# A change to a kernel

A Trainium2 kernel in raw Bass. Each change is traced through the code before it is run; then its result is given, and at the end why.

## The inputs

The reference program's inputs, by name, type and shape:

~~~text
r_ds_input: float32 [2048, 13]
r_sp_input: int32 [2048, 26]
L0_rec_emb_tables: float32 [26, 12500, 32]
L0_rec_lin_tables: float32 [26, 12500, 1]
L0_rec_lin_w: float32 [1, 13]
L0_rec_lin_b: float32 [1]
L0_rec_w1: float32 [256, 45]
L0_rec_b1: float32 [256]
L0_rec_w2: float32 [128, 256]
L0_rec_b2: float32 [128]
L0_rec_fw: float32 [1, 128]
L0_rec_fb: float32 [1]
~~~

## The kernel

This version passes the check below.

~~~python
import concourse.bass as bass
from concourse import mybir
from contextlib import ExitStack
def build_deep_fm(nc, dense, sparse, cols, table, tabs, w1x, w2t, b2c, fwc, wlx, out):
    fp32 = mybir.dt.float32
    bf16 = mybir.dt.bfloat16
    i32 = mybir.dt.int32
    ALU = mybir.AluOpType
    ACT = mybir.ActivationFunctionType
    AX = mybir.AxisListType
    P = 128
    B, DS = dense.shape
    F = sparse.shape[1]
    CATS = table.shape[0] // F
    W = table.shape[1]
    E = W - 1
    H1 = w1x.shape[1]
    H2 = w2t.shape[1]
    HC = H1 // P
    TILES = B // P
    X = w1x.shape[0]
    MMF = tabs.shape[0]
    GF = F - MMF
    TW = tabs.shape[2]
    J = P // E
    HIS = TW // W
    CHUNKS = HIS // J
    TB = 4
    BLOCKS = TILES // TB
    N = TB * P
    LO_BITS = 7
    J_BITS = 2
    GROUP = 5
    GROUPS = CHUNKS // GROUP
    SUB, HI = range(2)
    assert J == 1 << J_BITS and P == 1 << LO_BITS and CHUNKS % GROUP == 0 and MMF == 4
    codes_dram = nc.dram_tensor("codes_dram", (2, MMF * TILES, P), bf16).ap()
    ctx = ExitStack()
    with ctx:
        def sb(name, shape, dt=fp32):
            return ctx.enter_context(nc.sbuf_tensor(name, shape, dt))
        def pb(name, shape, dt=fp32):
            return ctx.enter_context(nc.psum_tensor(name, shape, dt))
        def sem(name):
            return ctx.enter_context(nc.semaphore(name))
        idx_raw = sb("idx_raw", [P, TILES * F], i32)
        idx_low = sb("idx_low", [P, TILES * F], i32)
        idx_wrap = sb("idx_wrap", [P, TILES * F], i32)
        field_base = sb("field_base", [P, TILES, F], i32)
        row_idx = sb("row_idx", [P, TILES * F], i32)
        idx_now = [sb(f"idx_now{k}", [P, GF], i32) for k in range(TB)]
        rows = [sb(f"rows{k}", [P, GF * W]) for k in range(TB)]
        squares = sb("squares", [P, GF * E])
        g_sum = sb("g_sum", [P, TB, W])
        g_sq = sb("g_sq", [P, TB, E])
        CR = MMF * TILES
        col_raw = sb("col_raw", [CR, P], i32)
        col_low = sb("col_low", [CR, P], i32)
        col_wrap = sb("col_wrap", [CR, P], i32)
        col_clip = sb("col_clip", [CR, P], i32)
        col_bits = sb("col_bits", [CR, 2, P], i32)
        col_code = sb("col_code", [CR, 2, P], bf16)
        codes = [sb(f"codes{n}", [P, 2, N], bf16) for n in range(MMF)]
        mm_clip = sb("mm_clip", [P, MMF, TILES], i32)
        lo_i = sb("lo_i", [P, MMF * TILES], i32)
        chunk_i = sb("chunk_i", [P, MMF * TILES], i32)
        lo_of = sb("lo_of", [P, MMF * TILES])
        chunk_of = sb("chunk_of", [P, MMF * TILES])
        column_i = sb("column_i", [P, P], i32)
        column = sb("column", [P, P], bf16)
        ident_bf = sb("ident_bf", [P, P], bf16)
        whereT = sb("whereT", [P, 2, N], bf16)
        part_i = sb("part_i", [P, 1], i32)
        sub_i = sb("sub_i", [P, 1], i32)
        part_id = sb("part_id", [P, 1])
        sub_id = sb("sub_id", [P, 1])
        stage = [sb(f"stage{k}", [P, TW]) for k in range(2)]
        part = [[sb(f"part{s}_{n}", [P, TW], bf16) for n in range(MMF)] for s in range(3)]
        gates = sb("gates", [P, CHUNKS + 1, N], bf16)
        picked_emb = sb("picked_emb", [P, N])
        picked_lin = sb("picked_lin", [HIS, N])
        picked_sq = sb("picked_sq", [P, N])
        emb_acc = sb("emb_acc", [P, N])
        lin_acc = sb("lin_acc", [HIS, N])
        sq_acc = sb("sq_acc", [P, N])
        dense_sb = sb("dense_sb", [P, TILES * DS])
        sum_all = sb("sum_all", [P, TB, W])
        sq_all = sb("sq_all", [P, TB, E])
        half_sq = sb("half_sq", [P, TB, E])
        x = sb("x", [P, TB, P])
        xT = sb("xT", [X, N])
        h1 = sb("h1", [P, HC, N])
        h2 = sb("h2", [P, N])
        y = sb("y", [P, TILES])
        ident = sb("ident", [P, P])
        fold = sb("fold", [P, E])
        ones = sb("ones", [P, 1])
        w1_sb = sb("w1_sb", [X, H1])
        w2_sb = sb("w2_sb", [P, HC, H2])
        b2_sb = sb("b2_sb", [H2, 1])
        fw_sb = sb("fw_sb", [H2, 1])
        wl_sb = sb("wl_sb", [X, 1])
        cand = [pb(f"cand{k}", [P, N]) for k in range(2)]
        lin_cand = pb("lin_cand", [P, N])
        where = [pb(f"where{k}", [P, 2 * N], bf16) for k in range(2)]
        small_ps = pb("small_ps", [P, N])
        xh_ps = pb("xh_ps", [P, N])
        h1_ps = [pb("h1_ps0", [P, N]), small_ps]
        sum_ps = small_ps[:, 0:TB * W].rearrange("p (i w) -> p i w", w=W)
        sq_ps = small_ps[:, TB * W:TB * (W + E)].rearrange("p (i e) -> p i e", e=E)
        y_ps = small_ps[:, TB * (W + E):TB * (W + E + 1)]
        idx_in = sem("idx_in")
        cols_in = sem("cols_in")
        dense_in = sem("dense_in")
        weights_in = sem("weights_in")
        stage_in = [sem(f"stage_in{k}") for k in range(2)]
        codes_out = sem("codes_out")
        codes_in = [sem(f"codes_in{n}") for n in range(MMF)]
        base_made = sem("base_made")
        ident_made = sem("ident_made")
        idx_step = sem("idx_step")
        col_step = sem("col_step")
        id_step = sem("id_step")
        idx_set = sem("idx_set")
        consts_made = sem("consts_made")
        part0_made = sem("part0_made")
        rest1_made = sem("rest1_made")
        part1_made = sem("part1_made")
        part2_made = sem("part2_made")
        gathered = [sem(f"gathered{k}") for k in range(TB)]
        squared = sem("squared")
        reduced = sem("reduced")
        mm_step = sem("mm_step")
        whereT_made = sem("whereT_made")
        where_made = sem("where_made")
        gates_made = sem("gates_made")
        gates_free = sem("gates_free")
        emb_picked = sem("emb_picked")
        cand_free = sem("cand_free")
        picked_squared = sem("picked_squared")
        summed = sem("summed")
        folded = sem("folded")
        totals = sem("totals")
        half_made = sem("half_made")
        x_made = sem("x_made")
        xT_done = sem("xT_done")
        xT_copied = sem("xT_copied")
        h1_done = sem("h1_done")
        h1_made = sem("h1_made")
        h2_done = sem("h2_done")
        h2_made = sem("h2_made")
        y_done = sem("y_done")
        y_made = sem("y_made")
        stored = sem("stored")
        block = ctx.enter_context(nc.Block())
        @block.sync
        def _(sp):
            sp.dma_start(idx_raw[:, :], sparse.rearrange("(p t) f -> p (t f)", p=P)).then_inc(idx_in, 16)
            sp.dma_start(col_raw[:, :], cols).then_inc(cols_in, 16)
            sp.dma_start(dense_sb[:, :], dense.rearrange("(p t) d -> p (t d)", p=P)).then_inc(dense_in, 16)
            sp.wait_ge(col_step, 8)
            sp.dma_start(codes_dram.rearrange("q r p -> r q p"), col_code[:, :, :]).then_inc(codes_out, 16)
            sp.wait_ge(codes_out, 16)
            def load_codes(b, n):
                src = codes_dram[:, bass.ds(b * TB + n * TILES, TB), :].rearrange("q t p -> q (t p)")
                sp.dma_start(codes[n][:, :, :], src.unsqueeze(0).broadcast_to([P, 2, N])).then_inc(codes_in[n], 16)
            for n in range(MMF):
                load_codes(0, n)
            sp.dma_start(w1_sb[:, :], w1x).then_inc(weights_in, 16)
            sp.dma_start(w2_sb[:, :, :], w2t.rearrange("(c p) n -> p c n", p=P)).then_inc(weights_in, 16)
            sp.dma_start(b2_sb[:, :], b2c).then_inc(weights_in, 16)
            sp.dma_start(fw_sb[:, :], fwc).then_inc(weights_in, 16)
            sp.dma_start(wl_sb[:, :], wlx).then_inc(weights_in, 16)
            with sp.Fori(1, BLOCKS) as b:
                for n in range(MMF):
                    sp.wait_ge(cand_free, b * MMF + (n - MMF + 3))
                    load_codes(b, n)
            sp.wait_ge(y_made, BLOCKS)
            sp.dma_start(out.rearrange("(p t) o -> p (t o)", p=P), y[:, :]).then_inc(stored, 16)
            sp.wait_ge(stored, 16)
        @block.gpsimd
        def _(pool):
            pool.iota(field_base[:, :, :], pattern=[[0, TILES], [CATS, F]], base=0,
                      channel_multiplier=0).then_inc(base_made, 1)
            pool.iota(part_i[:, :], pattern=[[0, 1]], base=0, channel_multiplier=1).then_inc(base_made, 1)
            pool.iota(column_i[:, :], pattern=[[1, P]], base=0, channel_multiplier=0).then_inc(base_made, 1)
            pool.memset(ident[:, :], 0.0).then_inc(ident_made, 1)
            pool.wait_ge(ident_made, 1)
            pool.affine_select(out=ident[:, :], in_=ident[:, :], compare_op=ALU.not_equal, fill=1.0,
                               base=0, pattern=[[-1, P]], channel_multiplier=1).then_inc(ident_made, 1)
            with pool.Fori(0, BLOCKS) as b:
                for k in range(TB):
                    pool.wait_ge(idx_set, b * TB + (k + 1))
                    pool.nop(nofuse=True)
                    for f in range(GF):
                        pool.indirect_dma_start(
                            out=rows[k][:, f * W:(f + 1) * W], out_offset=None,
                            in_=table[:, :],
                            in_offset=bass.IndirectOffsetOnAxis(ap=idx_now[k][:, f:f + 1], axis=0),
                        ).then_inc(gathered[k], 16)
        @block.vector
        def _(dve):
            dve.wait_ge(idx_in, 16)
            nc.vector.tensor_scalar(idx_low[:, :], idx_raw[:, :], CATS - 1, None, ALU.min).then_inc(idx_step, 1)
            dve.wait_ge(idx_step, 1)
            nc.vector.tensor_scalar(idx_wrap[:, :], idx_low[:, :], 0, CATS, ALU.is_lt, ALU.mult).then_inc(idx_step, 1)
            dve.wait_ge(idx_step, 2)
            nc.vector.tensor_tensor(idx_wrap[:, :], idx_low[:, :], idx_wrap[:, :], ALU.add).then_inc(idx_step, 1)
            dve.wait_ge(idx_step, 3)
            dve.wait_ge(base_made, 3)
            nc.vector.scalar_tensor_tensor(
                row_idx[:, :], idx_wrap[:, :], 0, field_base[:, :, :].rearrange("p t f -> p (t f)"),
                ALU.max, ALU.add).then_inc(idx_step, 1)
            dve.wait_ge(idx_step, 4)
            for k in range(TB):
                nc.vector.tensor_copy(idx_now[k][:, :], row_idx[:, k * F + MMF:(k + 1) * F]).then_inc(idx_set, 1)
            dve.wait_ge(cols_in, 16)
            nc.vector.tensor_scalar(col_low[:, :], col_raw[:, :], CATS - 1, None, ALU.min).then_inc(col_step, 1)
            dve.wait_ge(col_step, 1)
            nc.vector.tensor_scalar(col_wrap[:, :], col_low[:, :], 0, CATS, ALU.is_lt, ALU.mult).then_inc(col_step, 1)
            dve.wait_ge(col_step, 2)
            nc.vector.tensor_tensor(col_wrap[:, :], col_low[:, :], col_wrap[:, :], ALU.add).then_inc(col_step, 1)
            dve.wait_ge(col_step, 3)
            nc.vector.tensor_scalar(col_clip[:, :], col_wrap[:, :], 0, None, ALU.max).then_inc(col_step, 1)
            dve.wait_ge(col_step, 4)
            nc.vector.tensor_scalar(col_bits[:, SUB, :], col_clip[:, :], LO_BITS, J - 1,
                                    ALU.arith_shift_right, ALU.bitwise_and).then_inc(col_step, 1)
            nc.vector.tensor_scalar(col_bits[:, HI, :], col_clip[:, :], LO_BITS, None,
                                    ALU.arith_shift_right).then_inc(col_step, 1)
            dve.wait_ge(col_step, 6)
            for q in (SUB, HI):
                nc.vector.tensor_copy(col_code[:, q, :], col_bits[:, q, :]).then_inc(col_step, 1)
            nc.vector.tensor_scalar(mm_clip[:, :, :], idx_wrap[:, :].rearrange("p (t f) -> p f t", f=F)[:, 0:MMF, :],
                                    0, None, ALU.max).then_inc(mm_step, 1)
            dve.wait_ge(mm_step, 1)
            mm_flat = mm_clip[:, :, :].rearrange("p n t -> p (n t)")
            nc.vector.tensor_scalar(lo_i[:, :], mm_flat, P - 1, None, ALU.bitwise_and).then_inc(mm_step, 1)
            nc.vector.tensor_scalar(chunk_i[:, :], mm_flat, LO_BITS + J_BITS, None,
                                    ALU.arith_shift_right).then_inc(mm_step, 1)
            dve.wait_ge(mm_step, 3)
            nc.vector.tensor_copy(lo_of[:, :], lo_i[:, :]).then_inc(mm_step, 1)
            nc.vector.tensor_scalar(chunk_of[:, :], chunk_i[:, :], 1, None, ALU.add).then_inc(mm_step, 1)
            nc.vector.tensor_copy(column[:, :], column_i[:, :]).then_inc(mm_step, 1)
            dve.wait_ge(ident_made, 2)
            nc.vector.tensor_copy(ident_bf[:, :], ident[:, :]).then_inc(consts_made, 1)
            nc.vector.tensor_scalar(sub_i[:, :], part_i[:, :], E.bit_length() - 1, None,
                                    ALU.arith_shift_right).then_inc(id_step, 1)
            nc.vector.tensor_copy(part_id[:, :], part_i[:, :]).then_inc(consts_made, 1)
            dve.wait_ge(id_step, 1)
            nc.vector.tensor_copy(sub_id[:, :], sub_i[:, :]).then_inc(consts_made, 1)
            nc.vector.tensor_reduce(fold[:, :], ident[:, :].rearrange("p (j e) -> p e j", j=J), AX.X,
                                    ALU.add).then_inc(consts_made, 1)
            nc.vector.memset(ones[:, :], 1.0).then_inc(consts_made, 1)
            nc.vector.memset(x[:, :, :], 1.0).then_inc(consts_made, 1)
            nc.vector.memset(picked_sq[:, 0:1], 0.0).then_inc(cand_free, 2)
            nc.vector.memset(picked_sq[:, 1:2], 0.0).then_inc(gates_free, GROUPS)
            def rest1(n):
                dve.wait_ge(part0_made, n + 1)
                nc.vector.tensor_tensor(stage[n % 2][:, :], stage[n % 2][:, :], part[0][n][:, :],
                                        ALU.subtract).then_inc(rest1_made, 1)
            def rest2(n):
                dve.wait_ge(part1_made, n + 1)
                nc.vector.tensor_tensor(part[2][n][:, :], stage[n % 2][:, :], part[1][n][:, :],
                                        ALU.subtract).then_inc(part2_made, 1)
            def make_whereT(b, n):
                for i in range(TB):
                    at = bass.ds(b * TB + (n * TILES + i), 1)
                    last = nc.vector.tensor_scalar(whereT[:, n % 2, i * P:(i + 1) * P], column[:, :],
                                                   lo_of[:, at], chunk_of[:, at], ALU.is_equal, ALU.mult)
                last.then_inc(whereT_made, 1)
            def make_gates(b, n):
                j = b * MMF + n
                dve.wait_ge(where_made, j + 1)
                for g in range(GROUPS):
                    dve.wait_ge(gates_free, j * GROUPS + (g + 1))
                    for c in range(g * GROUP, (g + 1) * GROUP):
                        last = nc.vector.tensor_scalar(gates[:, c, :], where[n % 2][:, 0:N], float(c + 1), None,
                                                       ALU.is_equal)
                    if g == GROUPS - 1:
                        last = nc.vector.tensor_scalar(gates[:, CHUNKS, :], where[n % 2][:, 0:N], 0.0, None, ALU.is_gt)
                    last.then_inc(gates_made, 1)
            ADDS = 3 * (MMF - 1)
            def pick(b, n):
                j = b * MMF + n
                dve.wait_ge(gates_free, (j + 2) * GROUPS)
                dve.wait_ge(codes_in[n], (b + 1) * 16)
                if n > 1:
                    dve.wait_ge(summed, b * ADDS + 3 * (n - 1))
                emb, lin = (emb_acc, lin_acc) if n == 0 else (picked_emb, picked_lin)
                nc.vector.scalar_tensor_tensor(emb[:, :], codes[n][:, SUB, :], sub_id[:, 0:1], cand[n % 2][:, :],
                                               ALU.is_equal, ALU.mult).then_inc(emb_picked, 1)
                nc.vector.scalar_tensor_tensor(lin[:, :], codes[n][0:HIS, HI, :], part_id[0:HIS, 0:1],
                                               lin_cand[0:HIS, :], ALU.is_equal, ALU.mult).then_inc(cand_free, 1)
                if n > 0:
                    dve.wait_ge(emb_picked, j + 1)
                    if n == 1:
                        dve.wait_ge(picked_squared, j)
                    nc.vector.tensor_tensor(emb_acc[:, :], emb_acc[:, :], picked_emb[:, :],
                                            ALU.add).then_inc(summed, 1)
                    dve.wait_ge(cand_free, j + 3)
                    nc.vector.tensor_tensor(lin_acc[:, :], lin_acc[:, :], picked_lin[:, :],
                                            ALU.add).then_inc(summed, 1)
            def add_squares(b, n):
                if n > 0:
                    dve.wait_ge(picked_squared, b * MMF + (n + 1))
                    nc.vector.tensor_tensor(sq_acc[:, :], sq_acc[:, :], picked_sq[:, :],
                                            ALU.add).then_inc(summed, 1)
            def sum_tile(b, k, set_next):
                t = b * TB + k
                dve.wait_ge(gathered[k], (b + 1) * (16 * GF))
                nc.vector.tensor_reduce(
                    g_sum[:, k, :], rows[k][:, :].rearrange("p (f w) -> p w f", w=W),
                    AX.X, ALU.add).then_inc(reduced, 1)
                dve.wait_ge(squared, t + 1)
                nc.vector.tensor_reduce(
                    g_sq[:, k, :], squares[:, :].rearrange("p (f e) -> p e f", e=E),
                    AX.X, ALU.add).then_inc(reduced, 1)
                if set_next:
                    dve.wait_ge(reduced, 2 * t + 2)
                    nc.vector.tensor_copy(idx_now[k][:, :],
                                          row_idx[:, bass.ds((t + TB) * F + MMF, GF)]).then_inc(idx_set, 1)
            def pool_block(b):
                dve.wait_ge(folded, b + 1)
                dve.wait_ge(reduced, (b + 1) * (2 * TB))
                nc.vector.tensor_tensor(sum_all[:, :, :], g_sum[:, :, :], sum_ps, ALU.add).then_inc(totals, 1)
                nc.vector.tensor_tensor(sq_all[:, :, :], g_sq[:, :, :], sq_ps, ALU.add).then_inc(totals, 1)
                dve.wait_ge(totals, 2 * b + 2)
                nc.vector.scalar_tensor_tensor(half_sq[:, :, :], sum_all[:, :, 0:E], 0.5, sum_all[:, :, 0:E],
                                               ALU.mult, ALU.mult).then_inc(half_made, 1)
                nc.vector.tensor_copy(x[:, :, E:W], sum_all[:, :, E:W])
                nc.vector.tensor_copy(x[:, :, W:W + DS], dense_sb[:, bass.ds(b * (TB * DS), TB * DS)]
                                      .rearrange("p (i d) -> p i d", d=DS))
                dve.wait_ge(half_made, b + 1)
                nc.vector.scalar_tensor_tensor(x[:, :, 0:E], sq_all[:, :, :], -0.5, half_sq[:, :, :],
                                               ALU.mult, ALU.add).then_inc(x_made, 1)
                dve.wait_ge(xT_done, b + 1)
                nc.vector.tensor_copy(xT[:, :], xh_ps[0:X, :]).then_inc(xT_copied, 1)
            dve.wait_ge(mm_step, 6)
            for n in (0, 1):
                make_whereT(0, n)
            for n in (0, 1):
                rest1(n)
            for n in (0, 1):
                rest2(n)
            make_gates(0, 0)
            for n in (2, 3):
                rest1(n)
            for n in (2, 3):
                rest2(n)
            dve.wait_ge(dense_in, 16)
            def body(b, last):
                for n in range(MMF):
                    if n + 2 < MMF:
                        make_whereT(b, n + 2)
                    elif not last:
                        make_whereT(b + 1, n + 2 - MMF)
                    if n + 1 < MMF:
                        make_gates(b, n + 1)
                    elif not last:
                        make_gates(b + 1, 0)
                    pick(b, n)
                    sum_tile(b, n, not last)
                    add_squares(b, n)
                pool_block(b)
            with dve.Fori(0, BLOCKS - 1) as b:
                body(b, False)
            body(BLOCKS - 1, True)
        @block.scalar
        def _(act):
            def load_table(n):
                act.dma_start(stage[n % 2][:, :], tabs[n, :, :]).then_inc(stage_in[n % 2], 16)
            def part0(n):
                act.wait_ge(stage_in[n % 2], 16 * (n // 2 + 1))
                nc.scalar.copy(part[0][n][:, :], stage[n % 2][:, :]).then_inc(part0_made, 1)
            def part1(n):
                act.wait_ge(rest1_made, n + 1)
                nc.scalar.copy(part[1][n][:, :], stage[n % 2][:, :]).then_inc(part1_made, 1)
            for n in (0, 1):
                load_table(n)
            for n in (0, 1):
                part0(n)
            for n in (0, 1):
                part1(n)
            for n in (2, 3):
                act.wait_ge(part2_made, n - 1)
                load_table(n)
            for n in (2, 3):
                part0(n)
            for n in (2, 3):
                part1(n)
            act.wait_ge(weights_in, 16 * 5)
            with act.Fori(0, BLOCKS) as b:
                for n in range(MMF):
                    act.wait_ge(emb_picked, b * MMF + (n + 1))
                    src, dst = (emb_acc, sq_acc) if n == 0 else (picked_emb, picked_sq)
                    nc.scalar.activation(dst[:, :], src[:, :], ACT.Square).then_inc(picked_squared, 1)
                    act.wait_ge(gathered[n], (b + 1) * (16 * GF))
                    nc.scalar.activation(
                        squares[:, :].rearrange("p (f e) -> p f e", e=E),
                        rows[n][:, :].rearrange("p (f w) -> p f w", w=W)[:, :, 0:E],
                        ACT.Square).then_inc(squared, 1)
                for c in range(HC):
                    act.wait_ge(h1_done, b * HC + (c + 1))
                    nc.scalar.activation(h1[:, c, :], h1_ps[c][:, :], ACT.Relu).then_inc(h1_made, 1)
                act.wait_ge(h2_done, b + 1)
                nc.scalar.activation(h2[:, :], xh_ps[:, :], ACT.Relu, bias=b2_sb[:, 0:1]).then_inc(h2_made, 1)
                act.wait_ge(y_done, b + 1)
                nc.scalar.activation(y[:, bass.ds(b * TB, TB)], y_ps, ACT.Sigmoid).then_inc(y_made, 1)
        @block.tensor
        def _(pe):
            def turn_where(b, n):
                pe.wait_ge(whereT_made, b * MMF + (n + 1))
                for i in range(TB):
                    last = nc.tensor.transpose(where[n % 2][:, i * P:(i + 1) * P],
                                               whereT[:, n % 2, i * P:(i + 1) * P], ident_bf[:, :])
                last.then_inc(where_made, 1)
            def look_up(b, n, last_field=False):
                j = b * MMF + n
                pe.wait_ge(cand_free, j + 1)
                for g in range(GROUPS):
                    pe.wait_ge(gates_made, j * GROUPS + (g + 1))
                    for c in range(g * GROUP, (g + 1) * GROUP):
                        for s in range(3):
                            last = nc.tensor.matmul(cand[n % 2][:, :], part[s][n][:, c * P:(c + 1) * P],
                                                    gates[:, c, :], start=(c == 0 and s == 0),
                                                    stop=(c == CHUNKS - 1 and s == 2))
                    if g < GROUPS - 1:
                        last.then_inc(gates_free, 1)
                    if g == 0 and not last_field:
                        turn_where(b + (n + 1) // MMF, (n + 1) % MMF)
                pe.wait_ge(cand_free, j + 2)
                for s in range(3):
                    last = nc.tensor.matmul(lin_cand[0:HIS, :], part[s][n][:, CHUNKS * P:CHUNKS * P + HIS],
                                            gates[:, CHUNKS, :], start=(s == 0), stop=(s == 2))
                last.then_inc(gates_free, 1)
            def mlp(b):
                pe.wait_ge(summed, (b + 1) * (3 * (MMF - 1)))
                for i in range(TB):
                    t = slice(i * P, (i + 1) * P)
                    nc.tensor.matmul(sum_ps[:, i, 0:E], emb_acc[:, t], fold[:, :], start=True, stop=True)
                    nc.tensor.matmul(sum_ps[:, i, E:W], lin_acc[:, t], ones[0:HIS, :], start=True, stop=True)
                    last = nc.tensor.matmul(sq_ps[:, i, :], sq_acc[:, t], fold[:, :], start=True, stop=True)
                last.then_inc(folded, 1)
                pe.wait_ge(x_made, b + 1)
                for i in range(TB):
                    last = nc.tensor.transpose(xh_ps[:, i * P:(i + 1) * P], x[:, i, :], ident[:, :])
                last.then_inc(xT_done, 1)
                pe.wait_ge(xT_copied, b + 1)
                for c in range(HC):
                    nc.tensor.matmul(h1_ps[c][:, :], w1_sb[:, c * P:(c + 1) * P], xT[:, :],
                                     start=True, stop=True).then_inc(h1_done, 1)
                for c in range(HC):
                    pe.wait_ge(h1_made, b * HC + (c + 1))
                    last = nc.tensor.matmul(xh_ps[:, :], w2_sb[:, c, :], h1[:, c, :],
                                            start=(c == 0), stop=(c == HC - 1))
                last.then_inc(h2_done, 1)
                pe.wait_ge(h2_made, b + 1)
                for i in range(TB):
                    t = slice(i * P, (i + 1) * P)
                    nc.tensor.matmul(y_ps[:, i:i + 1], xT[:, t], wl_sb[:, :], start=True, stop=False)
                    last = nc.tensor.matmul(y_ps[:, i:i + 1], h2[:, t], fw_sb[:, :], start=False, stop=True)
                last.then_inc(y_done, 1)
            pe.wait_ge(consts_made, 1)
            turn_where(0, 0)
            pe.wait_ge(part2_made, 2)
            look_up(0, 0)
            pe.wait_ge(ident_made, 2)
            pe.wait_ge(weights_in, 16 * 5)
            pe.wait_ge(consts_made, 6)
            pe.wait_ge(part2_made, MMF)
            with pe.Fori(0, BLOCKS - 1) as b:
                for n in range(1, MMF):
                    look_up(b, n)
                look_up(b + 1, 0)
                mlp(b)
            for n in range(1, MMF):
                look_up(BLOCKS - 1, n, last_field=(n == MMF - 1))
            mlp(BLOCKS - 1)
def kernel(r_ds_input, r_sp_input, L0_rec_emb_tables, L0_rec_lin_tables, L0_rec_lin_w, L0_rec_lin_b,
           L0_rec_w1, L0_rec_b1, L0_rec_w2, L0_rec_b2, L0_rec_fw, L0_rec_fb):
    import numpy as np
    import concourse.bacc as bacc
    from concourse.bass_utils import run_bass_kernel_spmd
    ds, sp, emb, lin, lin_w, lin_b, w1, b1, w2, b2, fw, fb = (np.asarray(a) for a in (
        r_ds_input, r_sp_input, L0_rec_emb_tables, L0_rec_lin_tables, L0_rec_lin_w, L0_rec_lin_b,
        L0_rec_w1, L0_rec_b1, L0_rec_w2, L0_rec_b2, L0_rec_fw, L0_rec_fb))
    B = sp.shape[0]
    F, C, E = emb.shape
    H1, H2 = w1.shape[0], w2.shape[0]
    P, M = 128, 4
    HIS = -(-C // (4 * P)) * 4
    zero = np.zeros((1, H1), w1.dtype)
    one = np.ones((1, 1), w1.dtype)
    def by_lo(a):
        a = np.concatenate([a, np.zeros((M, HIS * P - C, a.shape[2]), a.dtype)], axis=1)
        return a.reshape(M, HIS, P, a.shape[2]).transpose(0, 2, 1, 3).reshape(M, P, HIS * a.shape[2])
    arrays = {
        "dense": ds,
        "sparse": sp,
        "cols": np.ascontiguousarray(sp[:, :M].reshape(P, B // P, M).transpose(2, 1, 0)).reshape(M * (B // P), P),
        "table": np.concatenate([emb, lin], axis=2).reshape(F * C, E + 1),
        "tabs": np.concatenate([by_lo(emb[:M]), by_lo(lin[:M])], axis=2),
        "w1x": np.concatenate([w1.T[:E], zero, w1.T[E:], b1.reshape(1, H1), zero], axis=0),
        "w2t": np.ascontiguousarray(w2.T),
        "b2c": b2.reshape(H2, 1),
        "fwc": fw.reshape(H2, 1),
        "wlx": np.concatenate([zero.reshape(H1, 1)[:E], one, lin_w.T, lin_b.reshape(1, 1), fb.reshape(1, 1)], axis=0),
    }
    nc = bacc.Bacc("TRN2", target_bir_lowering=False, num_devices=1)
    aps = [nc.dram_tensor(n, a.shape, mybir.dt.from_np(a.dtype), kind="ExternalInput").ap()
           for n, a in arrays.items()]
    out = nc.dram_tensor("out", (ds.shape[0], 1), mybir.dt.float32, kind="ExternalOutput").ap()
    build_deep_fm(nc, *aps, out)
    return run_bass_kernel_spmd(nc, [arrays], core_ids=[0]).results[0]["out"]
~~~

## The check

Each version is built for the chip and then run in the instruction-level simulator with its race detector on. The run must end, and the outputs must be finite and agree with the reference within bounds. A version can fail by a data race, a semaphore race, a deadlock, NaN or inf, wrong values, a read of memory that it has not written, or a refusal by the build. The simulator fills memory that was never written with NaN and refuses most reads of bytes that still belong to an earlier tile.

## Change 1, to the kernel above

~~~diff
--- before.py
+++ after.py
@@ -175,7 +175,7 @@
                 for n in range(MMF):
                     sp.wait_ge(cand_free, b * MMF + (n - MMF + 3))
                     load_codes(b, n)
-            sp.wait_ge(y_made, BLOCKS)
+            sp.wait_ge(y_made, BLOCKS + 1)
             sp.dma_start(out.rearrange("(p t) o -> p (t o)", p=P), y[:, :]).then_inc(stored, 16)
             sp.wait_ge(stored, 16)
         @block.gpsimd
@@ -201,19 +201,25 @@
         @block.vector
         def _(dve):
             dve.wait_ge(idx_in, 16)
-            nc.vector.tensor_scalar(idx_low[:, :], idx_raw[:, :], CATS - 1, None, ALU.min).then_inc(idx_step, 1)
-            dve.wait_ge(idx_step, 1)
-            nc.vector.tensor_scalar(idx_wrap[:, :], idx_low[:, :], 0, CATS, ALU.is_lt, ALU.mult).then_inc(idx_step, 1)
-            dve.wait_ge(idx_step, 2)
-            nc.vector.tensor_tensor(idx_wrap[:, :], idx_low[:, :], idx_wrap[:, :], ALU.add).then_inc(idx_step, 1)
-            dve.wait_ge(idx_step, 3)
-            dve.wait_ge(base_made, 3)
-            nc.vector.scalar_tensor_tensor(
-                row_idx[:, :], idx_wrap[:, :], 0, field_base[:, :, :].rearrange("p t f -> p (t f)"),
-                ALU.max, ALU.add).then_inc(idx_step, 1)
+            def table_rows(step, t0, t1):
+                c = slice(t0 * F, t1 * F)
+                nc.vector.tensor_scalar(idx_low[:, c], idx_raw[:, c], CATS - 1, None, ALU.min).then_inc(idx_step, 1)
+                dve.wait_ge(idx_step, step + 1)
+                nc.vector.tensor_scalar(idx_wrap[:, c], idx_low[:, c], 0, CATS, ALU.is_lt,
+                                        ALU.mult).then_inc(idx_step, 1)
+                dve.wait_ge(idx_step, step + 2)
+                nc.vector.tensor_tensor(idx_wrap[:, c], idx_low[:, c], idx_wrap[:, c], ALU.add).then_inc(idx_step, 1)
+                dve.wait_ge(idx_step, step + 3)
+                dve.wait_ge(base_made, 3)
+                nc.vector.scalar_tensor_tensor(
+                    row_idx[:, c], idx_wrap[:, c], 0, field_base[:, t0:t1, :].rearrange("p t f -> p (t f)"),
+                    ALU.max, ALU.add).then_inc(idx_step, 1)
+            table_rows(0, 0, TB)
             dve.wait_ge(idx_step, 4)
             for k in range(TB):
                 nc.vector.tensor_copy(idx_now[k][:, :], row_idx[:, k * F + MMF:(k + 1) * F]).then_inc(idx_set, 1)
+            table_rows(4, TB, TILES)
+            dve.wait_ge(idx_step, 8)
             dve.wait_ge(cols_in, 16)
             nc.vector.tensor_scalar(col_low[:, :], col_raw[:, :], CATS - 1, None, ALU.min).then_inc(col_step, 1)
             dve.wait_ge(col_step, 1)
@@ -319,22 +325,25 @@
                     dve.wait_ge(reduced, 2 * t + 2)
                     nc.vector.tensor_copy(idx_now[k][:, :],
                                           row_idx[:, bass.ds((t + TB) * F + MMF, GF)]).then_inc(idx_set, 1)
-            def pool_block(b):
-                dve.wait_ge(folded, b + 1)
-                dve.wait_ge(reduced, (b + 1) * (2 * TB))
-                nc.vector.tensor_tensor(sum_all[:, :, :], g_sum[:, :, :], sum_ps, ALU.add).then_inc(totals, 1)
-                nc.vector.tensor_tensor(sq_all[:, :, :], g_sq[:, :, :], sq_ps, ALU.add).then_inc(totals, 1)
-                dve.wait_ge(totals, 2 * b + 2)
-                nc.vector.scalar_tensor_tensor(half_sq[:, :, :], sum_all[:, :, 0:E], 0.5, sum_all[:, :, 0:E],
-                                               ALU.mult, ALU.mult).then_inc(half_made, 1)
-                nc.vector.tensor_copy(x[:, :, E:W], sum_all[:, :, E:W])
-                nc.vector.tensor_copy(x[:, :, W:W + DS], dense_sb[:, bass.ds(b * (TB * DS), TB * DS)]
+            def pool_tiles(b, m, k0, k1):
+                dve.wait_ge(folded, m + 1)
+                dve.wait_ge(reduced, b * (2 * TB) + 2 * k1)
+                nc.vector.tensor_tensor(sum_all[:, k0:k1, :], g_sum[:, k0:k1, :], sum_ps[:, k0:k1, :],
+                                        ALU.add).then_inc(totals, 1)
+                nc.vector.tensor_tensor(sq_all[:, k0:k1, :], g_sq[:, k0:k1, :], sq_ps[:, k0:k1, :],
+                                        ALU.add).then_inc(totals, 1)
+                dve.wait_ge(totals, 2 * m + 2)
+                nc.vector.scalar_tensor_tensor(half_sq[:, k0:k1, :], sum_all[:, k0:k1, 0:E], 0.5,
+                                               sum_all[:, k0:k1, 0:E], ALU.mult, ALU.mult).then_inc(half_made, 1)
+                nc.vector.tensor_copy(x[:, k0:k1, E:W], sum_all[:, k0:k1, E:W])
+                nc.vector.tensor_copy(x[:, k0:k1, W:W + DS],
+                                      dense_sb[:, bass.ds(b * (TB * DS) + k0 * DS, (k1 - k0) * DS)]
                                       .rearrange("p (i d) -> p i d", d=DS))
-                dve.wait_ge(half_made, b + 1)
-                nc.vector.scalar_tensor_tensor(x[:, :, 0:E], sq_all[:, :, :], -0.5, half_sq[:, :, :],
+                dve.wait_ge(half_made, m + 1)
+                nc.vector.scalar_tensor_tensor(x[:, k0:k1, 0:E], sq_all[:, k0:k1, :], -0.5, half_sq[:, k0:k1, :],
                                                ALU.mult, ALU.add).then_inc(x_made, 1)
-                dve.wait_ge(xT_done, b + 1)
-                nc.vector.tensor_copy(xT[:, :], xh_ps[0:X, :]).then_inc(xT_copied, 1)
+                dve.wait_ge(xT_done, m + 1)
+                nc.vector.tensor_copy(xT[:, k0 * P:k1 * P], xh_ps[0:X, k0 * P:k1 * P]).then_inc(xT_copied, 1)
             dve.wait_ge(mm_step, 6)
             for n in (0, 1):
                 make_whereT(0, n)
@@ -359,12 +368,17 @@
                     elif not last:
                         make_gates(b + 1, 0)
                     pick(b, n)
-                    sum_tile(b, n, not last)
+                    if not (last and n == TB - 1):
+                        sum_tile(b, n, not last)
                     add_squares(b, n)
-                pool_block(b)
+                if not last:
+                    pool_tiles(b, b, 0, TB)
             with dve.Fori(0, BLOCKS - 1) as b:
                 body(b, False)
             body(BLOCKS - 1, True)
+            pool_tiles(BLOCKS - 1, BLOCKS - 1, 0, TB - 1)
+            sum_tile(BLOCKS - 1, TB - 1, False)
+            pool_tiles(BLOCKS - 1, BLOCKS, TB - 1, TB)
         @block.scalar
         def _(act):
             def load_table(n):
@@ -389,23 +403,38 @@
             for n in (2, 3):
                 part1(n)
             act.wait_ge(weights_in, 16 * 5)
-            with act.Fori(0, BLOCKS) as b:
+            def square_picked(b, n):
+                act.wait_ge(emb_picked, b * MMF + (n + 1))
+                src, dst = (emb_acc, sq_acc) if n == 0 else (picked_emb, picked_sq)
+                nc.scalar.activation(dst[:, :], src[:, :], ACT.Square).then_inc(picked_squared, 1)
+            def square_tile(b, k):
+                act.wait_ge(gathered[k], (b + 1) * (16 * GF))
+                nc.scalar.activation(
+                    squares[:, :].rearrange("p (f e) -> p f e", e=E),
+                    rows[k][:, :].rearrange("p (f w) -> p f w", w=W)[:, :, 0:E],
+                    ACT.Square).then_inc(squared, 1)
+            def mlp(b, m, k0, k1):
+                t = slice(k0 * P, k1 * P)
+                for c in range(HC):
+                    act.wait_ge(h1_done, m * HC + (c + 1))
+                    nc.scalar.activation(h1[:, c, t], h1_ps[c][:, t], ACT.Relu).then_inc(h1_made, 1)
+                act.wait_ge(h2_done, m + 1)
+                nc.scalar.activation(h2[:, t], xh_ps[:, t], ACT.Relu, bias=b2_sb[:, 0:1]).then_inc(h2_made, 1)
+                act.wait_ge(y_done, m + 1)
+                nc.scalar.activation(y[:, bass.ds(b * TB + k0, k1 - k0)], y_ps[:, k0:k1],
+                                     ACT.Sigmoid).then_inc(y_made, 1)
+            with act.Fori(0, BLOCKS - 1) as b:
                 for n in range(MMF):
-                    act.wait_ge(emb_picked, b * MMF + (n + 1))
-                    src, dst = (emb_acc, sq_acc) if n == 0 else (picked_emb, picked_sq)
-                    nc.scalar.activation(dst[:, :], src[:, :], ACT.Square).then_inc(picked_squared, 1)
-                    act.wait_ge(gathered[n], (b + 1) * (16 * GF))
-                    nc.scalar.activation(
-                        squares[:, :].rearrange("p (f e) -> p f e", e=E),
-                        rows[n][:, :].rearrange("p (f w) -> p f w", w=W)[:, :, 0:E],
-                        ACT.Square).then_inc(squared, 1)
-                for c in range(HC):
-                    act.wait_ge(h1_done, b * HC + (c + 1))
-                    nc.scalar.activation(h1[:, c, :], h1_ps[c][:, :], ACT.Relu).then_inc(h1_made, 1)
-                act.wait_ge(h2_done, b + 1)
-                nc.scalar.activation(h2[:, :], xh_ps[:, :], ACT.Relu, bias=b2_sb[:, 0:1]).then_inc(h2_made, 1)
-                act.wait_ge(y_done, b + 1)
-                nc.scalar.activation(y[:, bass.ds(b * TB, TB)], y_ps, ACT.Sigmoid).then_inc(y_made, 1)
+                    square_picked(b, n)
+                    square_tile(b, n)
+                mlp(b, b, 0, TB)
+            for n in range(MMF - 1):
+                square_picked(BLOCKS - 1, n)
+                square_tile(BLOCKS - 1, n)
+            square_picked(BLOCKS - 1, MMF - 1)
+            mlp(BLOCKS - 1, BLOCKS - 1, 0, TB - 1)
+            square_tile(BLOCKS - 1, TB - 1)
+            mlp(BLOCKS - 1, BLOCKS, TB - 1, TB)
         @block.tensor
         def _(pe):
             def turn_where(b, n):
@@ -433,29 +462,30 @@
                     last = nc.tensor.matmul(lin_cand[0:HIS, :], part[s][n][:, CHUNKS * P:CHUNKS * P + HIS],
                                             gates[:, CHUNKS, :], start=(s == 0), stop=(s == 2))
                 last.then_inc(gates_free, 1)
-            def mlp(b):
+            def mlp(b, m, k0, k1):
                 pe.wait_ge(summed, (b + 1) * (3 * (MMF - 1)))
-                for i in range(TB):
+                for i in range(k0, k1):
                     t = slice(i * P, (i + 1) * P)
                     nc.tensor.matmul(sum_ps[:, i, 0:E], emb_acc[:, t], fold[:, :], start=True, stop=True)
                     nc.tensor.matmul(sum_ps[:, i, E:W], lin_acc[:, t], ones[0:HIS, :], start=True, stop=True)
                     last = nc.tensor.matmul(sq_ps[:, i, :], sq_acc[:, t], fold[:, :], start=True, stop=True)
                 last.then_inc(folded, 1)
-                pe.wait_ge(x_made, b + 1)
-                for i in range(TB):
+                pe.wait_ge(x_made, m + 1)
+                for i in range(k0, k1):
                     last = nc.tensor.transpose(xh_ps[:, i * P:(i + 1) * P], x[:, i, :], ident[:, :])
                 last.then_inc(xT_done, 1)
-                pe.wait_ge(xT_copied, b + 1)
+                pe.wait_ge(xT_copied, m + 1)
+                tiles = slice(k0 * P, k1 * P)
                 for c in range(HC):
-                    nc.tensor.matmul(h1_ps[c][:, :], w1_sb[:, c * P:(c + 1) * P], xT[:, :],
+                    nc.tensor.matmul(h1_ps[c][:, tiles], w1_sb[:, c * P:(c + 1) * P], xT[:, tiles],
                                      start=True, stop=True).then_inc(h1_done, 1)
                 for c in range(HC):
-                    pe.wait_ge(h1_made, b * HC + (c + 1))
-                    last = nc.tensor.matmul(xh_ps[:, :], w2_sb[:, c, :], h1[:, c, :],
+                    pe.wait_ge(h1_made, m * HC + (c + 1))
+                    last = nc.tensor.matmul(xh_ps[:, tiles], w2_sb[:, c, :], h1[:, c, tiles],
                                             start=(c == 0), stop=(c == HC - 1))
                 last.then_inc(h2_done, 1)
-                pe.wait_ge(h2_made, b + 1)
-                for i in range(TB):
+                pe.wait_ge(h2_made, m + 1)
+                for i in range(k0, k1):
                     t = slice(i * P, (i + 1) * P)
                     nc.tensor.matmul(y_ps[:, i:i + 1], xT[:, t], wl_sb[:, :], start=True, stop=False)
                     last = nc.tensor.matmul(y_ps[:, i:i + 1], h2[:, t], fw_sb[:, :], start=False, stop=True)
@@ -472,10 +502,12 @@
                 for n in range(1, MMF):
                     look_up(b, n)
                 look_up(b + 1, 0)
-                mlp(b)
+                mlp(b, b, 0, TB)
             for n in range(1, MMF):
                 look_up(BLOCKS - 1, n, last_field=(n == MMF - 1))
-            mlp(BLOCKS - 1)
+            mlp(BLOCKS - 1, BLOCKS - 1, 0, TB - 1)
+            pe.wait_ge(y_made, BLOCKS)
+            mlp(BLOCKS - 1, BLOCKS, TB - 1, TB)
 def kernel(r_ds_input, r_sp_input, L0_rec_emb_tables, L0_rec_lin_tables, L0_rec_lin_w, L0_rec_lin_b,
            L0_rec_w1, L0_rec_b1, L0_rec_w2, L0_rec_b2, L0_rec_fw, L0_rec_fb):
     import numpy as np
~~~

### Trace

1. Inventory of the diff, in order.
 - SP: the final wait becomes `y_made, BLOCKS + 1`.
 - DVE index setup: `table_rows(step, t0, t1)` runs on columns 0:TB*F (steps 0 to 4), then TB*F:TILES*F (steps 4 to 8). It touches `idx_low`, `idx_wrap`, `row_idx`, `idx_step`, with the `idx_now` copies between the calls.
 - DVE: `pool_block(b)` becomes `pool_tiles(b, m, k0, k1)`, with b addressing data and m counting semaphores.
 - DVE tail: the last `sum_tile` moves after a three-tile pool; a one-tile pool follows.
 - ACT: the block is split into helpers; the last block is peeled, with `mlp` called twice.
 - PE: `mlp(b, m, k0, k1)`; the last block is called twice, with `pe.wait_ge(y_made, BLOCKS)` between.

2. Index setup. The first call brings `idx_step` to 1, 2, 3, 4, waiting on each value before the dependent operation; `dve.wait_ge(idx_step, 4)` then precedes the `idx_now` copies, which read `row_idx` columns up to 4F, exactly those written. The second call gives 5, 6, 7, 8 with waits `step + 1` = 5, 6, 7. Its first operation has no wait in front, but its columns are disjoint and `idx_raw` is covered by `idx_in`. Is `idx_wrap` complete when `mm_clip` reads it? Value 7 is its last write, and `dve.wait_ge(idx_step, 8)` stands earlier on the same engine. The later `row_idx` columns read by `sum_tile` have the same wait. `field_base[:, t0:t1, :]` merges t and f contiguously.

3. Semaphore totals. Let L = BLOCKS - 1. The loop uses m = 0..L-1, then m = L and m = BLOCKS. `folded`, `xT_done`, `x_made`, `xT_copied`, `half_made`, `h2_done`, `h2_made`, `y_done`, `y_made` each gain one per m, ending at BLOCKS + 1; all waits are m + 1. `totals` gains two and is awaited at 2m + 2. `h1_done` and `h1_made` gain HC per m and are awaited at m*HC + c + 1. SP's wait for BLOCKS + 1 is therefore reached only by the final Sigmoid. Each of these has one incrementing engine, so no other increment can meet a wait early.

4. `reduced` in the tail. Tiles 0..2 of block L bring it to 8L + 6, and the first pool waits `b * (2 * TB) + 2 * k1` = 8L + 6. After the delayed tile it is 8L + 8, the second pool's wait. For a loop block the value is 8b + 8 as before.

5. Can the tail deadlock? DVE finishes body(L) with `add_squares(L, 3)`, which needs `picked_squared` 4L + 4. ACT issues `square_picked(L, 3)` before its first tail `mlp`, with no need of `square_tile(L, 3)`. PE then has `summed` 9(L + 1), folds tiles 0..2, and DVE's first pool gives `x_made`, then `xT_copied`. PE and ACT proceed through h1, h2 and y; `y_made` becomes BLOCKS. ACT runs `square_tile(L, 3)`, giving `squared` 4L + 4, which DVE's delayed `sum_tile` awaits. DVE and PE then meet through `folded` BLOCKS + 1. No cycle is present: PE's fold does not need g_sum.

6. Does the removed `sum_tile` from n = 3 take a needed wait with it? It held `gathered[3]` and `squared`. `add_squares(L, 3)` reads `picked_sq`, guarded by its own wait, and `sq_acc`, whose previous add is `summed` 9L + 6, awaited in `pick(L, 3)`. The needed waits stay.

7. `squares` overwritten early? `square_tile(L, 3)` comes after ACT's wait for `emb_picked` 4L + 4, which is incremented by a DVE instruction behind `sum_tile(L, 2)`'s reduction. Moreover ACT's tail mlp depends on PE waiting for `x_made`, which follows DVE's wait for `reduced` 8L + 6. The reader has finished. `rows[3]` is stable: no next gather is triggered, as `set_next` is False.

8. The shared bank `small_ps`. With E = P/J = 32 and W = 33, sum_ps takes columns 0:132, sq_ps 132:260, y_ps 260:264, and `h1_ps[1]` covers 0:512. In the first tail call PE's h1 write over 0:384 comes after `x_made`, so DVE has read sums of tiles 0..2. ACT's h1 read is done before `h2_made`, so y writes are safe. Could the second fold write the bank while ACT reads y_ps? `pe.wait_ge(y_made, BLOCKS)` orders it. The Trainium skill's PSUM page makes same-bank access by two engines an error even at other columns, so this wait is essential, and it is there. During the second fold DVE only waits on `folded`, and ACT only squares SBUF data.
 Tile 3's fold outputs (99:132, 228:260) are written anew after the first h1 overwrote those columns, so DVE does not read stale h1 data. Its h1 write at 384:512 follows `x_made` of BLOCKS + 1.

9. Accumulation bits: `start=True` clears the whole bank's bits on the quadrants its output touches. The y pairs run start then accumulate back to back per column; finished columns are not accumulated again. The h2 pair on xh_ps uses c = 0 start, c = 1 accumulate over the same slice, with only waits between and h1_ps in other banks. The first h1 tail group is complete before the second begins.

10. Other tile-3 buffers. `xh_ps[:, 384:512]`: the second transpose follows PE's `h2_made` and `y_made` waits, so ACT's read of that bank is over; DVE's copy is covered by `xT_copied`. `xT` columns 384:512: earlier readers are PE matmuls before the transpose that raises `xT_done` BLOCKS + 1; the Trainium skill says matmuls complete in program order. `h1` and `h2` slices: old readers ended before `h2_done` and `y_done` of block L-1. `x[:, 3]` was read by block L-1's transposes, awaited through `xT_done`. The x columns past W + DS still hold 1.0.

11. Block boundary: PE's tail fold for block L against ACT's y read of block L-1. `summed` requires `picked_squared` values issued by ACT after that read, as before.

12. Legality: `sum_ps[:, k0:k1, :]` with an SBUF operand is one PSUM input. Free sizes 384 and 128 fit a bank. The one-tile shapes [P, 1, 33], [P, 1, 32] agree on both sides; `y_ps[:, 3:4]` matches `y[:, ds(4L + 3, 1)]`. Integer b in `bass.ds` already occurs in body(BLOCKS - 1, True). No allocation is added.

13. Weighing. No fault was met. The riskiest new access is the second fold into `small_ps` beside ACT's y_ps read, closed by `pe.wait_ge(y_made, BLOCKS)`; next is the delayed reduction, closed by `reduced` at 8L + 6 and 8L + 8. The forecast is a pass.

Verdict before the run: it passes the check (chance of passing: 94 in 100).

### Result

The version passed the check.

## Why change 1 passed

A near version failed with a data race:

~~~text
PsumBankConflict: PSUM bank conflict (core 0): Activation READ(small_ps) and the earlier PE WRITE(small_ps) both use PSUM bank 5, partitions 0-31, and nothing orders them: the earlier instruction is PE instruction #1421 and engine Activation is only synchronized with PE instructions through #1418.
Prior Instruction I-2193 :  PE Matmult out=[dt.float32@small_ps_set+228:[[512, 128], [1, 32]]] in=[dt.float32@fold_set:[[32, 128], [1, 32]], dt.float32@sq_acc_set+384:[[512, 128], [1, 128]]] start_tensor_calc=True stop_tensor_calc=True tile_size=(128, 128) tile_position=(0, 0)  update:S[folded]++1
[cut]
~~~

From that version to this one:

~~~diff
--- before.py
+++ after.py
@@ -507,4 +507,5 @@
                 look_up(BLOCKS - 1, n, last_field=(n == MMF - 1))
             mlp(BLOCKS - 1, BLOCKS - 1, 0, TB - 1)
+            pe.wait_ge(y_made, BLOCKS)
             mlp(BLOCKS - 1, BLOCKS, TB - 1, TB)
 def kernel(r_ds_input, r_sp_input, L0_rec_emb_tables, L0_rec_lin_tables, L0_rec_lin_w, L0_rec_lin_b,
~~~

The riskiest place is the second tail fold. `sum_ps`, `sq_ps` and `y_ps` are views of `small_ps`, and the Trainium skill's PSUM page makes two engines using one bank and quadrant at once an error even at disjoint columns. That page and the message agree, and this rule decides the case.

After the first tail `mlp`, PE raises `y_done` and ACT starts the Sigmoid that reads `y_ps`. PE's next wait, on `summed`, is already met, so its fold could start at once. The added `pe.wait_ge(y_made, BLOCKS)` closes this: the loop gives `y_made` BLOCKS - 1 increments, and the first tail Sigmoid the next.

The near version lacks only that line. Its message names PE #1421 writing `small_ps` at +228, which is tile 3's `sq_ps` (132 + 3·32), with `S[folded]++1`. ACT is synchronized only through #1418, likely the last y matmul; the three tile-3 fold matmuls follow it. The ACT read is not identified; it is likely the Sigmoid on `y_ps`.

In the kernel before the change, one fold per block waited on `summed`, which needs `picked_squared` from ACT instructions queued after the earlier Sigmoid. A split within one block has no such chain. A chip run of the near version is not run.

The trace in hindsight. The forecast was right. Step 8 decided it: it named the second fold beside ACT's `y_ps` read and the wait that orders them. Its columns 99:132 and 228:260 recount correctly, and the near message's +228 agrees. One statement there is false: "During the second fold DVE only waits on `folded`". DVE may then still be running `sum_tile(BLOCKS - 1, TB - 1, False)`, two reductions; these touch only SBUF, so the conclusion holds. The simulator pass supports the deadlock and counter checks of steps 3 to 5. No step rested on left-out lines.

To carry over. When a once-per-block stage is split into two passes within a block, check every PSUM bank that the second pass writes against the other engine's last read in the first pass, because a semaphore chain that ordered successive blocks may already be satisfied.
